# Masked cross-attention, then kNN attention weighted by spherical offset features

A Trainium2 kernel in Tile, and a series of changes to it. Each change is traced through the code, then its result is given.

Per batch the kernel runs eight-head attention over 64-token chunks with a masked residual and normalization, finds 30 nearest neighbours per point, turns neighbour offsets into spherical features, and passes these through three batch-normalized layers to weight a neighbour sum. `step(s)` interleaves the work of several tiles and batches, and `plan` and `do` place per-batch functions at whole and half steps. `features` is a generator that `turn` advances one segment per call; its `f_` and `h_` scratch tiles have one buffer per tag in `p1`. Features travel through the DRAM tiles `sph_d`, where `clear` fills the two spare rows of each 32-row group and `fetch` later reads the whole tile. Tile accesses give the semaphores between engines, and `written_order` adds dependencies that keep each engine's instructions in traced order.

## The inputs

The reference program's inputs, by name, type and shape:

~~~text
x: float32 [32, 128, 1024]
ctx_4096: float32 [32, 128, 1024]
mask_Bx1x4096_ff1: float32 [32, 1, 1024]
L0_xattn_W_in: float32 [384, 128]
L0_xattn_b_in: float32 [384]
L0_xattn_W_out: float32 [128, 128]
L0_xattn_b_out: float32 [128]
L1_xattn_W1: float32 [6, 6]
L1_xattn_g1: float32 [6]
L1_xattn_b1: float32 [6]
L1_xattn_W2: float32 [3, 6]
L1_xattn_g2: float32 [3]
L1_xattn_b2: float32 [3]
L1_xattn_W3: float32 [1, 3]
L1_xattn_g3: float32 [1]
L1_xattn_b3: float32 [1]
~~~

## The kernel

This version passes the check below. Parts that the changes do not touch are left out, as marked.

~~~python
import math
from contextlib import ExitStack, contextmanager
import concourse.bass as bass
import concourse.tile as tile
from concourse import mybir
from concourse.masks import make_identity
from concourse._compat import with_exitstack
F32 = mybir.dt.float32
U32 = mybir.dt.uint32
I32 = mybir.dt.int32
BF16 = mybir.dt.bfloat16
F16 = mybir.dt.float16
AF = mybir.ActivationFunctionType
ALU = mybir.AluOpType
AX = mybir.AxisListType
P = 128
HEADS = 8
CHUNK = 64
KNN = 30
EPS = 1e-5
TINY = 1e-20
NEG = -1e9
OFF = 1536.0
SLOPE = 0.2
GONE = -3.0e38
PI = math.pi
LN_EXP = "natural_log_exp_and_others"
@contextmanager
def written_order(tc):
    block = tc.nc.cur_bb
    traced = block.bb.instructions
    last = traced[-1]
    yield
    assert tc.nc.cur_bb is block
    start = next(k for k in reversed(range(len(traced))) if traced[k] is last) + 1
    before = {}
    for i in traced[start:]:
        if i.engine in before:
            tc.add_manual_dep(
# ... lines 40 to 48 left out
def kernel_body(ctx: ExitStack, tc: tile.TileContext, aps: dict, out: bass.AP):
    nc = tc.nc
    x_d, ctx_d, mask_d = aps["x"], aps["ctx_4096"], aps["mask_Bx1x4096_ff1"]
    B, C, T = x_d.shape
    assert C == P and T == 1024
    NJ = T // P
    NH = T // 512
    NCH = T // CHUNK
    E = NJ * KNN
    SL = 32
    DH = C // HEADS
    const = ctx.enter_context(tc.tile_pool(name="const", bufs=1))
    cx_first = const.tile([P, T], F32, tag="cx_first", name="cx_first")
    nc.sync.dma_start(cx_first, ctx_d[0])
    dram = ctx.enter_context(tc.tile_pool(name="dram", bufs=1, space=bass.MemoryType.DRAM))
    ident = const.tile([P, P], F32, tag="ident", name="ident")
    make_identity(nc, ident)
    identb = const.tile([P, P], BF16, tag="identb", name="identb")
    nc.vector.tensor_copy(identb, ident)
    neghalf = const.tile([P, 3], F32, tag="neghalf", name="neghalf")
    nc.vector.memset(neghalf, -0.5)
    avg = const.tile([P, P], F32, tag="avg", name="avg")
    nc.vector.memset(avg, 1.0 / P)
    ones3 = const.tile([P, P], BF16, tag="ones3", name="ones3")
# ... lines 73 to 82 left out
    neg3 = const.tile([P, 1], F32, tag="neg3", name="neg3")
# ... lines 84 to 89 left out
    pi = const.tile([P, 4], I32, tag="pi", name="pi")
# ... lines 91 to 93 left out
    pf = const.tile([P, 8], F32, tag="pf", name="pf")
# ... lines 95 to 100 left out
    less_p = const.tile([P, 1], F32, tag="less_p", name="less_p")
    nc.vector.tensor_scalar_mul(less_p, pcol, -1.0)
    less_lo = const.tile([P, 1], F32, tag="less_lo", name="less_lo")
    nc.vector.tensor_scalar_mul(less_lo, lo_p, -1.0)
    own2 = const.tile([P, NJ, 2, 2], F16, tag="own2", name="own2")
# ... lines 106 to 112 left out
    def column(name, value):
        t = const.tile([P, 1], F32, tag=name, name=name)
        nc.vector.memset(t, value)
        return t
# ... lines 117 to 120 left out
    ident1 = const.tile([P, P], F16, tag="ident1", name="ident1")
    nc.vector.tensor_copy(ident1, ident)
    ident8 = const.tile([P, P], F16, tag="ident8", name="ident8")
    nc.vector.tensor_scalar_mul(ident8, ident, -8.0)
    offs = const.tile([P, 1], F32, tag="offs", name="offs")
    nc.vector.memset(offs, 8.0 * OFF)
    nc.vector.memset(offs[0:SL], -OFF)
    sel = const.tile([P, 4, 3], F32, tag="sel", name="sel")
# ... lines 129 to 138 left out
    win = const.tile([P, 3 * C], F32, tag="win", name="win")
    nc.sync.dma_start(win, aps["W_inT"])
    wout = const.tile([P, C], F32, tag="wout", name="wout")
    nc.sync.dma_start(wout, aps["W_outT"])
    cols = const.tile([P, 5], F32, tag="cols", name="cols")
    b_in = aps["L0_xattn_b_in"]
    for i in range(3):
        nc.sync.dma_start(cols[:, i : i + 1], b_in[i * C : (i + 1) * C].unsqueeze(1))
    nc.sync.dma_start(cols[:, 3:4], aps["L0_xattn_b_out"].unsqueeze(1))
    nc.vector.tensor_scalar_mul(cols[:, 4:5], cols[:, 0:1], 1.0 / math.sqrt(DH))
    bk, bv, bo, bq = cols[:, 1:2], cols[:, 2:3], cols[:, 3:4], cols[:, 4:5]
    def spread(name, n):
        t = const.tile([P, n], F32, tag=name, name=name)
        w = aps[f"L1_xattn_{name}"]
        if len(w.shape) == 2:
            w = w.rearrange("a b -> (a b)")
        nc.sync.dma_start(t, w.partition_broadcast(P))
        return t
    w1 = spread("W1", 36).rearrange("p (j f) -> p j f", f=6)
# ... lines 158 to 160 left out
    wm = const.tile([P, 6, 1], F32, tag="wm", name="wm")
    nc.vector.tensor_reduce(wm, w1[:, :, 3:6], AX.X, ALU.add)
    nc.vector.tensor_scalar_mul(wm, wm, -1.0 / 3.0)
    we = const.tile([P, 6, 3], F32, tag="we", name="we")
    nc.vector.tensor_add(we, w1[:, :, 0:3], w1[:, :, 3:6])
    nc.vector.tensor_add(we, we, wm.to_broadcast([P, 6, 3]))
    NQ = 40
    NR = P * E // NQ
    assert NR * NQ == P * E and NR % 2 == 0 and NR // 2 <= 512
    def places(name, groups, channels):
        t = const.tile([P, groups, channels, 10], F32, tag=name, name=name)
        nc.gpsimd.memset(t, 0.0)
        nc.gpsimd.affine_select(
            out=t, in_=t, compare_op=ALU.not_equal, fill=1.0, base=0,
            pattern=[[-P // groups, groups], [-10, channels], [-1, 10]], channel_multiplier=1,
        )
        own = const.tile([P, channels], F32, tag=f"{name}_c", name=f"{name}_c")
        nc.vector.tensor_reduce(own, t.rearrange("p r c q -> p c r q"), AX.XY, ALU.add)
        own_q = const.tile([P, 10], F32, tag=f"{name}_q", name=f"{name}_q")
        nc.vector.tensor_reduce(own_q, t.rearrange("p r c q -> p q (r c)"), AX.X, ALU.add)
        return t, own, own_q
    at3, own_c, own_q3 = places("at3", 4, 3)
    _, own_n, own_q6 = places("at6", 2, 6)
    own_q = const.tile([P, 4, 10], F32, tag="own_q", name="own_q")
    nc.vector.tensor_reduce(own_q, at3.rearrange("p r c q -> p r q c"), AX.X, ALU.add)
    def of_channel(name, own, w, n):
        t = const.tile(list(w.shape), F32, tag=f"{name}_t", name=f"{name}_t")
        c = const.tile([P, n], F32, tag=name, name=name)
        nc.vector.tensor_mul(t, w, own.unsqueeze(1).to_broadcast(list(w.shape)))
        nc.vector.tensor_reduce(c, t, AX.X, ALU.add)
        return c
    def matrix(name, own, own_q, w, n, width):
        m = const.tile([P, width], F32, tag=name, name=name)
        nc.vector.memset(m, 0.0)
        nc.vector.tensor_mul(
            m[:, 0 : 10 * n].rearrange("p (n q) -> p n q", q=10),
            own_q.unsqueeze(1).to_broadcast([P, n, 10]),
            of_channel(f"{name}_w", own, w, n).unsqueeze(2).to_broadcast([P, n, 10]),
        )
        return m
    PAIRS = ((0, 1), (0, 2), (1, 2))
    kv = const.tile([P, 6, 6], F32, tag="kv", name="kv")
    tot = const.tile([P, 6, 1], F32, tag="tot", name="tot")
# ... lines 204 to 217 left out
    mx3 = const.tile([P, 64], F32, tag="mx3", name="mx3")
# ... lines 219 to 223 left out
    avg_c = const.tile([P, 4, 32], F32, tag="avg_c", name="avg_c")
# ... lines 225 to 231 left out
    avg_h = const.tile([P, P], F32, tag="avg_h", name="avg_h")
# ... lines 233 to 238 left out
    def root(pool, dst, v, shape, tag):
        rc = pool.tile(shape, F32, tag=f"{tag}_rc", name=f"{tag}_rc")[0 : dst.shape[0]]
        nc.scalar.activation(dst, v, AF.Sqrt)
        nc.vector.reciprocal(rc, dst)
        nc.vector.tensor_mul(rc, rc, v)
        nc.vector.tensor_add(rc, rc, dst)
        nc.vector.tensor_scalar_mul(dst, rc, 0.5)
    x1_d = [dram.tile([P, T], F32, tag=f"x1_{b}", name=f"x1_{b}") for b in range(B)]
    xt_d = [dram.tile([P, T], F32, tag=f"xt_{b}", name=f"xt_{b}") for b in range(B)]
    sph_d = [dram.tile([P, NR], F32, tag=f"sph_{b}", name=f"sph_{b}") for b in range(B)]
    z_d = [dram.tile([P * E], F32, tag=f"z_{b}", name=f"z_{b}") for b in range(B)]
    hl_d = [
        [dram.tile([2 * SL, P], BF16, tag=f"hl_{b}_{j}", name=f"hl_{b}_{j}") for j in range(NJ)]
        for b in range(B)
    ]
    nb_d = [
        dram.tile([4, 2 * SL, NJ, 32], BF16, tag=f"nb_{b}", name=f"nb_{b}") for b in range(B)
    ]
    st1 = const.tile([P, 6, B, 6], F32, tag="st1", name="st1")
    with ExitStack() as part:
        p1 = part.enter_context(tc.tile_pool(name="p1", bufs=1))
        p2 = part.enter_context(tc.tile_pool(name="p2", bufs=2))
        p3 = part.enter_context(tc.tile_pool(name="p3", bufs=3))
        ps_pd = part.enter_context(tc.tile_pool(name="ps_pd", bufs=2, space=bass.MemoryType.PSUM))
        ps_sc = part.enter_context(tc.tile_pool(name="ps_sc", bufs=1, space=bass.MemoryType.PSUM))
        ps_g = part.enter_context(tc.tile_pool(name="ps_g", bufs=2, space=bass.MemoryType.PSUM))
        ps_1 = part.enter_context(tc.tile_pool(name="ps_1", bufs=2, space=bass.MemoryType.PSUM))
        vxs, kxs, mb3s, nx3s, wts = [], [], [], [], []
        for j in range(NJ):
            w = p1.tile([P, 3, SL], F16, tag=f"wt{j}", name=f"wt{j}")
            nc.gpsimd.memset(w[:, 0, :], 0.0)
            nc.gpsimd.tensor_copy(w[:, 1:3, KNN:SL], own2[:, j])
            wts.append(w)
        for i in range(2):
            k = p1.tile([P, HEADS, 512], F32, tag=f"kx{i}", name=f"kx{i}")
            nc.vector.memset(k, 0.0)
            kxs.append(k)
            v = p1.tile([P, NCH, 4, 2, DH], F32, tag=f"vx{i}", name=f"vx{i}")
            nc.gpsimd.memset(v, 0.0)
            vxs.append(v)
            for name, rows in (("mb3", mb3s), ("nx3", nx3s)):
                m = p1.tile([P, T], BF16, tag=f"{name}{i}", name=f"{name}{i}")
                nc.gpsimd.memset(m, 0.0)
                rows.append(m)
        def clear(b):
            rest = sph_d[b].rearrange("(r x) n -> r x n", x=32)[:, 30:32]
            nothing = kxs[0][P - 8 : P].rearrange("p h t -> p (h t)")
            nc.sync.dma_start(rest, nothing[:, 0:NR])
        def load_ctx(b):
            if b == 0:
                cx = cx_first
            else:
                cx = p2.tile([P, T], F32, tag="cx", name=f"cx_{b}")
                nc.sync.dma_start(cx, ctx_d[b])
            per[b] = dict(cx=cx)
        def load_mask(b):
            mb = p2.tile([P, T], F32, tag="mb", name=f"mb_{b}")
            nc.sync.dma_start(mb, mask_d[b, 0].partition_broadcast(P))
            per[b].update(mb=mb)
        def load_rest(b):
            xb = p2.tile([P, T], F32, tag="xb", name=f"xb_{b}")
            nc.sync.dma_start(xb, x_d[b])
            per[b].update(xb=xb)
        def squares(b):
            cx = per[b]["cx"]
            sq = p1.tile([P, T], F32, tag="sq", name=f"sq_{b}")
            nc.scalar.activation(sq, cx, AF.Square)
            pc = ps_1.tile([P, NJ, 4], F32, tag="ps1", name=f"ps_c_{b}")
            of_lo = cx.rearrange("p (h l) -> p l h", l=NJ)
            for j in range(NJ):
                nc.tensor.transpose(pc[:, j, 0:3], of_lo[0:3, j, :], ident[0:3, 0:3])
            tf = p2.tile([P, 3, NJ], F32, tag="tf", name=f"tf_{b}")
            nc.scalar.copy(tf, pc[:, :, 0:3].rearrange("p j c -> p c j"))
            per[b].update(sq=sq, tf=tf)
        def sum_squares(b):
            sq = per[b]["sq"]
            pn = ps_1.tile([P, NJ], F32, tag="ps1", name=f"ps_n_{b}")
            for j in range(NJ):
                nc.tensor.matmul(
                    pn[:, j : j + 1], sq[:, j * P : (j + 1) * P], neghalf[:, 0:1],
                    start=True, stop=True,
                )
            nf = p1.tile([P, NJ], F32, tag="nf", name=f"nf_{b}")
            nc.scalar.copy(nf, pn)
            per[b].update(nf=nf)
        def split_squares(b):
            nf = per[b]["nf"]
            n3 = p1.tile([P, NJ, 4], BF16, tag="n3", name=f"n3_{b}")
            for i in range(3):
                nc.gpsimd.tensor_copy(n3[:, :, i], nf)
                if i < 2:
                    nc.gpsimd.tensor_sub(nf, nf, n3[:, :, i])
            per[b].update(n3=n3)
        def turn_squares(b):
            n3 = per[b]["n3"]
            pt = ps_1.tile([3, T], BF16, tag="ps1", name=f"ps_m_{b}")
            for j in range(NJ):
                nc.tensor.transpose(pt[:, j * P : (j + 1) * P], n3[:, j, 0:3], identb)
            nc.scalar.copy(nx3s[b % 2][0:3, :], pt)
        def split_channels(b):
            tp = p2.tile([P, 3, 32], BF16, tag="tp", name=f"tp_{b}", bufs=3)
            tf = per[b]["tf"]
            nc.gpsimd.memset(tp, 0.0)
            for i in range(3):
                dst = tp[:, i, 0:24].rearrange("p (c j) -> p c j", c=3)
                nc.gpsimd.tensor_copy(dst, tf)
                if i < 2:
                    nc.gpsimd.tensor_sub(tf, tf, dst)
            rel = p2.tile([P, 3, E], F32, tag="rel", name=f"rel_{b}")
            per[b].update(tp=tp, rel=rel)
        def mask_bias(b):
            for h in range(NH):
                sl = slice(h * 512, (h + 1) * 512)
                nc.gpsimd.tensor_scalar(
                    mb3s[b % 2][0:3, sl], per[b]["mb"][0:3, sl], 0.0, neg3[0:3, :],
                    ALU.is_le, ALU.mult,
                )
        def values(b):
            cx = per[b]["cx"]
            vx = vxs[b % 2]
            for g in range(NCH // 8):
                ps = ps_1.tile([P, 8, 4, DH], F32, tag="ps1", name=f"ps_v_{b}_{g}")
                for c in range(8):
                    t0 = (g * 8 + c) * CHUNK
                    for d in range(2):
                        nc.tensor.matmul(
                            ps[d * CHUNK : (d + 1) * CHUNK, c, :, :],
                            cx[:, t0 : t0 + CHUNK],
                            win[:, 2 * C : 3 * C].rearrange(
                                "p (a e f) -> p a e f", e=2, f=DH
# ... lines 369 to 375 left out
        def project(b, h):
            cx = per[b]["cx"]
            sl = slice(h * 512, (h + 1) * 512)
            qT = p2.tile([P, 512], F32, tag="qT", name=f"qT_{b}_{h}")
            ps = ps_1.tile([P, 512], F32, tag="ps1", name=f"ps_q_{b}_{h}")
            nc.tensor.matmul(ps, win[:, 0:C], cx[:, sl], start=True, stop=True)
            nc.scalar.activation(qT, ps, AF.Identity, bias=bq, scale=1.0 / math.sqrt(DH))
            kT = p2.tile([P, 512], F32, tag="kT", name=f"kT_{b}_{h}", bufs=1)
            ps = ps_1.tile([P, 512], F32, tag="ps1", name=f"ps_k_{b}_{h}")
            nc.tensor.matmul(ps, win[:, C : 2 * C], cx[:, sl], start=True, stop=True)
            nc.scalar.activation(kT, ps, AF.Identity, bias=bk)
            proj[b, h] = (qT, kT)
        def by_head(b, h):
            qT, kT = proj[b, h]
            kx = kxs[h]
            for i in range(HEADS):
                rows = slice(i * DH, (i + 1) * DH)
                nc.sync.dma_start(kx[rows, i, :], kT[rows])
            proj[b, h] = (qT, kx)
        def scores(s):
            b, h, pr = s // NJ, s % NJ // 4, s % 4
            qT, kx = proj[b, h]
            sc = ps_sc.tile([P, HEADS, CHUNK], F32, tag="sc", name=f"sc_{s}")
# ... lines 399 to 416 left out
        def exponents(s):
            sc = pairs[s]
            mx = p2.tile([P, HEADS], F32, tag="mx", name=f"mx_{s}")
            nc.vector.tensor_reduce(mx, sc, AX.X, ALU.max, negate=True)
            pr_t = p2.tile([P, HEADS, CHUNK], F32, tag="pr", name=f"pr_{s}")
            sm = p2.tile([P, HEADS, 1], F32, tag="sm", name=f"sm_{s}")
# ... lines 423 to 428 left out
        def normalize(s):
            pr_t, sm = pairs[s]
            nc.vector.reciprocal(sm, sm)
            nc.gpsimd.tensor_mul(pr_t, pr_t, sm.to_broadcast([P, HEADS, CHUNK]))
        def turned(s):
            flat = pairs[s][0].rearrange("p h k -> p (h k)")
            pt = ps_1.tile([P, 4, P], F32, tag="ps1", name=f"ps_pt_{s}")
            for hp in range(4):
                nc.tensor.transpose(pt[:, hp, :], flat[:, hp * P : (hp + 1) * P], ident)
            pairs[s] = pt
        def turned_copy(s):
            pts = p2.tile([P, 4, P], F32, tag="pts", name=f"pts_{s}")
            nc.scalar.copy(pts, pairs[s])
            pairs[s] = pts
        def attend(s):
            b, h, pr = s // NJ, s % NJ // 4, s % 4
            pts = pairs.pop(s)
            if pr == 0:
                outs[b, h] = p2.tile([P, 512], F32, tag="ots", name=f"ots_{b}_{h}")
            ot = ps_1.tile([P, P], F32, tag="ps1", name=f"ps_ot_{s}")
# ... lines 449 to 462 left out
        def attended(b, h):
            y = ps_1.tile([P, 512], F32, tag="ps1", name=f"ps_y_{b}_{h}")
            nc.tensor.matmul(y, wout, outs.pop((b, h)), start=True, stop=True)
            ys = p2.tile([P, 512], F32, tag="ys", name=f"ys_{b}_{h}", bufs=1)
            nc.scalar.activation(ys, y, AF.Identity, bias=bo)
            outs[b, h] = ys
        def residual(b, h):
            xb, mb = per[b]["xb"], per[b]["mb"]
            sl = slice(h * 512, (h + 1) * 512)
            ys = outs.pop((b, h))
            nc.gpsimd.tensor_mul(ys, ys, mb[:, sl])
            nc.gpsimd.tensor_add(xb[:, sl], xb[:, sl], ys)
        def moments1(b, h):
            xb = per[b]["xb"]
            if h == 0:
                norms[b] = p2.tile([P, NH, 6], F32, tag="lnst", name=f"lnst_{b}")
            nc.vector.bn_stats(norms[b][:, h, :], xb[:, h * 512 : (h + 1) * 512])
        def norm1(b):
            mv = p2.tile([P, 2], F32, tag="lnmv", name=f"lnmv_{b}")
            nc.vector.bn_aggr(mv, norms[b])
            sd = p2.tile([P, 1], F32, tag="lnsd", name=f"lnsd_{b}")
            nc.gpsimd.tensor_scalar(mv[:, 1:2], mv[:, 1:2], EPS, None, ALU.add)
            norms[b] = (mv, sd)
        def norm_log(b):
            mv, sd = norms[b]
            nc.scalar.activation(sd, mv[:, 1:2], AF.Ln)
        def norm_root(b):
            mv, sd = norms[b]
            nc.scalar.activation(sd, sd, AF.Exp, scale=-0.5)
        def norm_step(b):
            mv, sd = norms[b]
            rc = p2.tile([P, 1], F32, tag="lnrc", name=f"lnrc_{b}")
            nc.gpsimd.tensor_mul(rc, sd, sd)
            nc.gpsimd.tensor_mul(rc, rc, mv[:, 1:2])
            nc.gpsimd.tensor_scalar(rc, rc, -0.5, 1.5, ALU.mult, ALU.add)
            nc.gpsimd.tensor_mul(sd, sd, rc)
            nc.gpsimd.tensor_scalar(mv[:, 0:1], mv[:, 0:1], sd, -1.0, ALU.mult, ALU.mult)
        def norm4(b):
            mv, sd = norms.pop(b)
            r = per[b]["xb"]
            nc.scalar.activation(r, r, AF.Identity, bias=mv[:, 0:1], scale=sd)
            nc.sync.dma_start(x1_d[b], r)
        def transposed(b):
            r = per[b]["xb"]
            xt = p1.tile([P, T], F32, tag="xt", name=f"xt_{b}")
            for g in range(NJ // 4):
                px = ps_1.tile([P, 512], F32, tag="ps1", name=f"ps_x_{b}_{g}")
# ... lines 510 to 515 left out
                nc.scalar.copy(xt[:, g * 512 : (g + 1) * 512], px)
            nc.sync.dma_start(xt_d[b], xt)
        def distances(s):
            b, j = s // NJ, s % NJ
            cx, nx3 = per[b]["cx"], nx3s[b % 2]
            pds = []
            for h in range(NH):
                pd = ps_pd.tile([P, 512], F32, tag="pd", name=f"pd_{s}_{h}")
# ... lines 524 to 530 left out
        def distances_copy(s):
            ds = p2.tile([P, T], F32, tag="ds", name=f"ds_{s}")
            for h, pd in enumerate(near[s]):
                nc.scalar.copy(ds[:, h * 512 : (h + 1) * 512], pd)
            top = p3.tile([P, SL], F32, tag="top", name=f"top_{s}")
            idx = p3.tile([P, SL], U32, tag="idx", name=f"idx_{s}")
            near[s] = (ds, top, idx)
        def eight(s, i):
            ds, top, idx = near[s]
            sl = slice(i * 8, (i + 1) * 8)
            nc.vector.max(top[:, sl], ds)
            nc.vector.max_index(idx[:, sl], top[:, sl], ds)
            if i < 3:
                nc.vector.match_replace(ds, top[:, sl], ds, GONE)
        def split_indices(s):
            idx = near[s][2][:, 0:KNN]
            wt = wts[s % NJ][:, :, 0:KNN]
            nc.scalar.copy(wt[:, 2, :], idx)
            nc.scalar.activation(wt[:, 1, :], idx, AF.Identity, bias=near8, scale=1.0 / 8.0)
        def turn_indices(s):
            wt = wts[s % NJ].rearrange("p a s -> p (a s)")
            pt = ps_1.tile([2 * SL, P], F32, tag="ps1", name=f"ps_hl_{s}")
            nc.tensor.matmul(pt, wt[:, SL : 3 * SL], ident1, start=True, stop=False)
            nc.tensor.matmul(pt, wt[:, 0 : 2 * SL], ident8, start=False, stop=True)
            near[s] = pt
        def spread_indices(s):
            b, j = s // NJ, s % NJ
            ht = p3.tile([2 * SL, P], BF16, tag="ht", name=f"ht_{s}")
            nc.scalar.activation(ht, near[s], AF.Identity, bias=offs[0 : 2 * SL, :])
            d = hl_d[b][j]
            nc.sync.dma_start(d, ht)
            nc.sync.dma_start(
                nb_d[b].rearrange("a s j g -> s a j g")[:, :, j, :],
                ht.rearrange("s (a g) -> s a g", a=4),
            )
            hb = p2.tile([P, SL * P], BF16, tag="hb", name=f"hb_{s}")
            nc.sync.dma_start(hb, d[0:SL, :].rearrange("s n -> (s n)").partition_broadcast(P))
            lb = p3.tile([P, 8 * P], BF16, tag="lb", name=f"lb_{s}")
            for e in range(4):
                nc.sync.dma_start(
                    lb[e * 32 : (e + 1) * 32, :],
                    d[SL + e * 8 : SL + (e + 1) * 8, :]
# ... lines 573 to 576 left out
        def last_onehot(s):
            rest = near[s][0][:, 3 * 8 * P :]
            nc.scalar.activation(rest, rest, AF.Abs, bias=less_p)
            nc.scalar.activation(rest, rest, AF.Relu, bias=1.0, scale=-1.0)
        def onehot(s):
            oh, lb = near[s]
# ... lines 583 to 587 left out
            for r in range(2):
                pg = ps_g.tile([P, 512], F32, tag="g", name=f"ps_g_{s}_{r}")
# ... lines 590 to 600 left out
        def gate(s):
            passed = p2.tile([1, 1], BF16, tag="passed", name=f"passed_{s}")
            nc.gpsimd.tensor_copy(passed, gates.pop(s)[0:1, 0:1])
        def lows(s):
            lb = near[s][1]
            nc.scalar.activation(lb, lb, AF.Abs, bias=less_lo)
            nc.scalar.activation(lb, lb, AF.Relu, bias=1.0, scale=-1.0)
        def evicted(s):
            lb, pgs = near[s]
            mk = p2.tile([P, 8, P], F32, tag="mk", name=f"mk_{s}")
            for r, pg in enumerate(pgs):
                nc.scalar.copy(
                    mk[:, r * 4 : r * 4 + 4, :].rearrange("p k n -> p (k n)"), pg
                )
            near[s] = (lb, mk)
        def masked(s):
            lb, mk = near[s]
            for r in range(2):
                half = mk[:, r * 4 : r * 4 + 4, :].rearrange("p k n -> p (k n)")
                nc.gpsimd.tensor_mul(half, half, lb[:, r * 512 : (r + 1) * 512])
        def summed(s):
            mk = near[s][1]
            pr = ps_1.tile([P, SL, 3], F32, tag="psr", name=f"ps_r_{s}", bufs=1)
# ... lines 624 to 632 left out
        def found(s):
            got = p2.tile([P, SL, 3], F32, tag="got", name=f"got_{s}")
            nc.scalar.copy(got, near[s])
            near[s] = got
        def relative(s):
            b, j = s // NJ, s % NJ
            got = near.pop(s)
            nc.gpsimd.tensor_sub(
                per[b]["rel"][:, :, j * KNN : (j + 1) * KNN].rearrange("p c k -> p k c"),
                got[:, 0:KNN, :],
                got[:, KNN : KNN + 1, :].to_broadcast([P, KNN, 3]),
            )
        def features(b):
            rel = per[b]["rel"]
            ft = lambda tag: p1.tile([P, 2, E], F32, tag=f"f_{tag}", name=f"f_{tag}_{b}")
            half = lambda tag: p1.tile([P, E], F32, tag=f"h_{tag}", name=f"h_{tag}_{b}")
            V, G = nc.vector, nc.gpsimd if b < B - 1 else nc.vector
            sph = p2.tile([P, 3, E], F32, tag="sph", name=f"sph_{b}")
            sqr = p1.tile([P, 3, E], F32, tag="f_sqr", name=f"f_sqr_{b}")
            nc.scalar.activation(sqr, rel, AF.Square)
            ax, fy, ay = ft("ax"), ft("fy"), ft("ay")
            nc.scalar.activation(ax[:, 1, :], rel[:, 0, :], AF.Abs)
            nc.scalar.copy(fy[:, 0, :], rel[:, 2, :])
            nc.scalar.copy(fy[:, 1, :], rel[:, 1, :])
            nc.scalar.activation(ay, fy, AF.Abs)
            s2 = ft("s2")
            G.tensor_add(s2[:, 1, :], sqr[:, 0, :], sqr[:, 1, :])
            G.tensor_add(s2[:, 0, :], s2[:, 1, :], sqr[:, 2, :])
            yield
            vv, inv = ft("vv"), ft("inv")
            G.tensor_scalar(vv, s2, TINY, None, ALU.max)
            left = half("left")
            G.tensor_scalar(left, rel[:, 0, :], 0.0, None, ALU.is_lt)
            yield
            G.tensor_scalar(s2, s2, TINY, None, ALU.is_ge)
            yield
            nc.scalar.activation(inv, vv, AF.Ln, scale=1024.0)
            yield
            nc.scalar.activation(inv, inv, AF.Exp, scale=-0.5, bias=log_less)
            rr, d = ft("rr"), ft("d")
            G.tensor_mul(rr, vv, inv)
            G.tensor_mul(d, rr, rr)
            yield
            G.tensor_sub(d, vv, d)
            G.tensor_mul(d, d, inv)
            yield
            G.tensor_scalar(d, d, 0.5, None, ALU.mult)
            G.tensor_add(sph[:, 0, :], d[:, 0, :], rr[:, 0, :])
            G.tensor_add(ax[:, 0, :], d[:, 1, :], rr[:, 1, :])
            yield
            nc.scalar.activation(fy, fy, AF.Sign, scale=1e20, bias=nought_up)
            yield
            big, least, inv = ft("vv"), ft("rr"), ft("inv")
            V.scalar_tensor_tensor(big, ay, 0.0, ax, ALU.max, ALU.max)
            V.scalar_tensor_tensor(least, ay, -GONE, ax, ALU.min, ALU.min)
            swap = ft("d")
            G.tensor_sub(swap, ay, ax)
            G.tensor_scalar(swap, swap, 0.0, None, ALU.is_gt)
            yield
            nc.scalar.activation(inv, big, AF.Ln, bias=least_side)
            yield
            nc.scalar.activation(inv, inv, AF.Exp, scale=-1.0)
            t, e = ft("ay"), ft("ax")
            G.tensor_mul(t, least, inv)
            G.tensor_mul(e, t, big)
            yield
            G.tensor_sub(e, least, e)
            G.tensor_mul(e, e, inv)
            G.tensor_add(t, t, e)
            yield
            yield
            nc.scalar.activation(t, t, AF.Arctan)
            nc.scalar.preload_act_table_set(LN_EXP)
            yield
            turn = ft("vv")
            G.tensor_scalar(turn, t, -2.0, PI / 2, ALU.mult, ALU.add)
            G.tensor_mul(turn, turn, swap)
            G.tensor_add(t, t, turn)
            yield
            back = half("back")
            G.tensor_scalar(back, t[:, 1, :], -2.0, PI, ALU.mult, ALU.add)
            G.tensor_mul(back, back, left)
            G.tensor_add(t[:, 1, :], t[:, 1, :], back)
            G.tensor_mul(t, t, fy)
            yield
            G.tensor_mul(sph[:, 1:3, :], t, s2)
            for r in range(4):
                rows = sph_d[b][32 * r : 32 * r + 30].rearrange("(c q) n -> c (q n)", c=3)
                nc.sync.dma_start(
                    rows.rearrange("c (p e) -> p c e", e=E), sph[32 * r : 32 * r + 32]
                )
            sums = []
            for i, (u, v) in enumerate(PAIRS):
                s = p1.tile([P, E], F32, tag=f"h_s{i}", name=f"h_s{i}_{b}")
                G.tensor_add(s, sph[:, u, :], sph[:, v, :])
                sums.append(s)
            yield
            yield
            for c in range(3):
                V.bn_stats(st1[:, c, b, :], sph[:, c, :])
            yield
            for i, s in enumerate(sums):
                V.bn_stats(st1[:, 3 + i, b, :], s)
        per, proj, pairs, outs, norms, near, feats, gates = {}, {}, {}, {}, {}, {}, {}, {}
        extras = {}
        def plan(step, f, *args):
            extras.setdefault(step, []).append((f, args))
        def do(step):
            for f, args in extras.pop(step, []):
                f(*args)
        def turn(b):
            if b not in feats:
                feats[b] = features(b)
            next(feats[b], None)
        S = B * NJ
        TURNS = 20
        for b in range(B):
            t0 = b * NJ
            if b > 0:
                plan(t0 - 7, load_ctx, b)
                plan(t0 - 6, load_mask, b)
                plan(t0 + 1, load_rest, b)
                plan(t0 - 6, squares, b)
                plan(t0 - 5.5, sum_squares, b)
                plan(t0 - 5, split_squares, b)
                plan(t0 - 5, split_channels, b)
                plan(t0 - 4.5, turn_squares, b)
                plan(t0 - 4, mask_bias, b)
                plan(t0 - 3, project, b, 0)
                plan(t0 - 2.5, by_head, b, 0)
                plan(t0 - 2, values, b)
            plan(t0 + 1, project, b, 1)
            plan(t0 + 1.5, by_head, b, 1)
            for h in range(NH):
                done = t0 + 4 * h + 4
                plan(done, attended, b, h)
                plan(done + 1, residual, b, h)
                plan(done + 2, moments1, b, h)
            plan(t0 + 10.5, norm1, b)
            plan(t0 + 12, norm_log, b)
            plan(t0 + 12.5, norm_root, b)
            plan(t0 + 12.5, norm_step, b)
            plan(t0 + 13.5, norm4, b)
            plan(t0 + 14, transposed, b)
            for i in range(TURNS):
                plan(t0 + 11 + (i if b < B - 1 else i // 2) / 2, turn, b)
            plan(t0 + 3, clear, b)
        def step(s):
            now = 0 <= s < S
            past = lambda lag: 0 <= s - lag < S
            if past(2):
                last_onehot(s - 2)
            if now and s > 0:
                exponents(s)
            if past(1):
                split_indices(s - 1)
            if 0 <= s and s + 1 < S:
                distances(s + 1)
            if past(1):
                turn_indices(s - 1)
                spread_indices(s - 1)
            if now:
                eight(s, 0)
            if past(1):
                turned(s - 1)
            if 0 <= s and s + 1 < S:
                distances_copy(s + 1)
            if past(1):
                turned_copy(s - 1)
            if past(2):
                lows(s - 2)
                onehot(s - 2)
                gate(s - 2)
            if past(3):
                masked(s - 3)
            if past(1):
                attend(s - 1)
            if past(4):
                found(s - 4)
                relative(s - 4)
            if now:
                eight(s, 1)
                if s == 0:
                    exponents(s)
            do(s - 0.5)
            if s + 1 < S and s >= 0:
                scores(s + 1)
            if past(2):
                evicted(s - 2)
            if past(3):
                summed(s - 3)
            if now:
                eight(s, 2)
                normalize(s)
            do(s)
            if now:
                eight(s, 3)
# ... lines 830 to 849 left out
    epool = ctx.enter_context(tc.tile_pool(name="epool", bufs=1))
    Z = epool.tile([P, B, E], F32, tag="Z", name="Z")
    def lrelu(dst, src, a, s, i):
        nc.scalar.activation(
            dst, src, AF.Identity, bias=s[:, i : i + 1], scale=a[:, i : i + 1]
        )
        nc.vector.scalar_tensor_tensor(dst, dst, SLOPE, dst, ALU.mult, ALU.max)
    with ExitStack() as part:
        q1 = part.enter_context(tc.tile_pool(name="q1", bufs=1))
        q2 = part.enter_context(tc.tile_pool(name="q2", bufs=2))
        ps_q = part.enter_context(tc.tile_pool(name="ps_q", bufs=3, space=bass.MemoryType.PSUM))
        small = lambda name, n: q1.tile([P, n], F32, tag=name, name=name)
        def moments(layer, n, stats, rows, mean_of):
            name = f"bn{layer}"
            mv = q1.tile([P, n, 2], F32, tag=f"{name}mv", name=f"{name}mv")
            for i in range(n):
                nc.vector.bn_aggr(mv[0:rows, i, :], stats[0:rows, i, :, :])
            M = mean_of.shape[-1]
            m, v, vs = small(f"{name}m", n), small(f"{name}v", n), small(f"{name}vs", n)
            pm = ps_q.tile([P, 2, 512], F32, tag="ps_h", name=f"{name}pm")[:, 0, 0:n]
# ... lines 870 to 875 left out
            pv = ps_q.tile([P, 2, 512], F32, tag="ps_h", name=f"{name}pv")[:, 0, 0:n]
# ... lines 877 to 879 left out
        def norm(layer, n, m, v, g, be):
            name = f"bn{layer}"
            M = m.shape[0]
            out_pool = epool if layer == 2 else q1
            a = out_pool.tile([P, n], F32, tag=f"{name}a", name=f"{name}a")[0:M]
            s = out_pool.tile([P, n], F32, tag=f"{name}s", name=f"{name}s")[0:M]
# ... lines 886 to 893 left out
        def first():
            m, v = moments(0, 6, st1, P, avg)
            t = q1.tile([P, 6], F32, tag="m1t", name="m1t")
            mean, var = small("m1mean", 1), small("m1var", 1)
            nc.vector.tensor_mul(t[:, 0:3], we_n, m[:, 0:3])
            nc.vector.tensor_reduce(mean, t[:, 0:3], AX.X, ALU.add)
            nc.vector.tensor_mul(t, kv_n, v)
            nc.vector.tensor_reduce(var, t, AX.X, ALU.add)
            nc.vector.tensor_scalar_max(var, var, 0.0)
            return mean, var
        st2 = q1.tile([P, 1, 2 * B, 6], F32, tag="st2", name="st2")
        st3 = q1.tile([P, 1, B, 6], F32, tag="st3", name="st3")
        L2 = q1.tile([P, B, NR], F32, tag="L2", name="L2")
        half = NR // 2
        feat, hidden, second_ps = {}, {}, {}
        def fetch(b):
            feat[b] = q2.tile([P, NR], F32, tag="F", name=f"F_{b}", bufs=6)
            nc.sync.dma_start(feat[b], sph_d[b])
        def leaky(h, src, a, s):
            nc.scalar.activation(h, src, AF.Identity, bias=s, scale=a)
            nc.vector.scalar_tensor_tensor(h, h, SLOPE, h, ALU.mult, ALU.max)
        TURNS = [(r, (r + w) % 2) for w in range(2) for r in range(4)]
        def first_layer(b):
            x = feat.pop(b)
            pss = [
                ps_q.tile([P, 2, 512], F32, tag="ps_h", name=f"ps_h_{b}_{k}") for k in range(2)
            ]
            for r, i in TURNS:
                rows = slice(32 * r, 32 * r + 30)
                nc.tensor.matmul(
# ... lines 924 to 927 left out
            for k, ps in enumerate(pss):
                h = q2.tile([P, NR], F32, tag=f"h{k}", name=f"h_{b}_{k}", bufs=3)
                leaky(h.rearrange("p (i r) -> p i r", i=2), ps[:, :, 0:half], a1, s1)
                hidden[b].append(h)
        def second_layer(b):
            ps = ps_q.tile([P, 2, 512], F32, tag="ps_l", name=f"ps_l_{b}", bufs=1)
            hs = hidden.pop(b)
            for r, i in TURNS:
                rows = slice(64 * (r % 2), 64 * (r % 2) + 64)
                nc.tensor.matmul(
                    ps[32 * r : 32 * r + 32, i, 0:half],
                    mx2[rows], hs[r // 2][rows, i * half : (i + 1) * half],
                    start=True, stop=True,
                )
            nc.scalar.copy(L2[:, b, :].rearrange("p (i r) -> p i r", i=2), ps[:, :, 0:half])
        def stats2(b):
            for i in range(2):
                nc.vector.bn_stats(
                    st2[:, 0, 2 * b + i, :], L2[:, b, i * half : (i + 1) * half]
                )
        def third_in(b):
            x = L2[:, b, :]
            leaky(x, x, a2, s2)
        def third_layer(b):
            ps = ps_q.tile([P, 2, 512], F32, tag="ps_h", name=f"ps_z_{b}")[:, 0, :]
# ... lines 953 to 957 left out
            z = q2.tile([P, half], F32, tag="z", name=f"zz_{b}", bufs=5)
# ... lines 959 to 961 left out
            for i in range(2):
                nc.sync.dma_start(rows[i], z[i * 64 : i * 64 + NQ])
        def by_point(b):
            nc.sync.dma_start(Z[:, b, :], z_d[b].rearrange("(p e) -> p e", e=E))
        def stats3(b):
            nc.vector.bn_stats(st3[:, 0, b, :], hidden.pop(b))
# ... lines 968 to 991 left out
    r1 = ctx.enter_context(tc.tile_pool(name="r1", bufs=1))
    r2 = ctx.enter_context(tc.tile_pool(name="r2", bufs=2))
    r3 = ctx.enter_context(tc.tile_pool(name="r3", bufs=3))
    ps_s = ctx.enter_context(tc.tile_pool(name="ps_s", bufs=5, space=bass.MemoryType.PSUM))
    ps_a = ctx.enter_context(tc.tile_pool(name="ps_a", bufs=2, space=bass.MemoryType.PSUM))
    ihi = r1.tile([P, 4, 1, 32], BF16, tag="ihi", name="ihi")
# ... lines 998 to 1001 left out
    ilo = r1.tile([P, 1, NJ], BF16, tag="ilo", name="ilo")
# ... lines 1003 to 1007 left out
    for i in range(2):
        t = r1.tile([P, NJ, SL], F32, tag=f"pad{i}", name=f"pad{i}")
        nc.gpsimd.memset(t, 0.0)
        pads.append(t)
    for i in range(3):
        t = r1.tile([P, 4, 3, 32, NJ], BF16, tag=f"apart{i}", name=f"apart{i}")
        (nc.vector if i else nc.gpsimd).memset(t, 0.0)
        apart.append(t)
    def weights(b):
        hi = r2.tile([P, NJ, 32], BF16, tag="hi", name=f"hi_{b}")
        co = r2.tile([P, NJ, 32], BF16, tag="co", name=f"co_{b}")
        for a in range(4):
            rows = slice(a * 32, (a + 1) * 32)
            nc.sync.dma_start(hi[rows], nb_d[b][a, 0:SL])
            nc.sync.dma_start(co[rows], nb_d[b][a, SL : 2 * SL])
        yield
        eq = r2.tile([P, NJ * 32, NJ], BF16, tag="eq", name=f"eq_{b}")
        nc.vector.tensor_tensor(
# ... lines 1026 to 1031 left out
        lrelu(z, z, a3, s3, 0)
        yield
        zk = z.rearrange("p (j k) -> p j k", k=KNN)
        m = r2.tile([P, NJ, 1], F32, tag="am", name=f"am_{b}")
        nc.vector.tensor_reduce(m, zk, AX.X, ALU.max)
        nc.vector.tensor_sub(zk, zk, m.to_broadcast([P, NJ, KNN]))
        nc.scalar.activation(z, z, AF.Exp)
        yield
        nc.vector.tensor_reduce(m, zk, AX.X, ALU.add)
        nc.vector.reciprocal(m, m)
        pad = pads[b % 2]
        nc.vector.tensor_mul(pad[:, :, 0:KNN], zk, m.to_broadcast([P, NJ, KNN]))
        at = r2.tile([P, NJ * 32], F32, tag="at", name=f"at_{b}")
        nc.vector.transpose(at, pad.rearrange("p j k -> p (j k)"))
        ap = r2.tile([P, 3, NJ * 32, NJ], BF16, tag="ap", name=f"ap_{b}")
        for i in range(3):
            yield
            nc.scalar.copy(ap[:, i], at.unsqueeze(2).to_broadcast([P, NJ * 32, NJ]))
            if i < 2:
# ... lines 1051 to 1053 left out
    def build(t):
# ... lines 1055 to 1060 left out
        bc = r3.tile([P, 3, 32, NJ], BF16, tag="bc", name=f"bc_{t}")
# ... lines 1062 to 1066 left out
        for a in range(4):
            rows = slice(a * 32, (a + 1) * 32)
            nc.sync.dma_start(bm[rows, a], bc[rows])
        h32 = r3.tile([P, 1, 32, 32], BF16, tag="h32", name=f"h32_{t}")
        nc.scalar.copy(h32[:, 0], hi[:, j, :].unsqueeze(2).to_broadcast([P, 32, 32]))
        yield
        oh = r3.tile([P, 32, 4, 32], BF16, tag="oh", name=f"oh3_{t}")
        nc.vector.tensor_tensor(
# ... lines 1075 to 1080 left out
    def load1(b):
        xb = r2.tile([P, T], F32, tag="x1", name=f"x1r_{b}")
        nc.sync.dma_start(xb, x1_d[b])
        xt = r2.tile([P, NJ, C], F32, tag="xt", name=f"xtr_{b}")
        nc.sync.dma_start(xt.rearrange("p j c -> p (j c)"), xt_d[b])
        return xb, xt
    def product(b, h):
        xt = loaded[b][1]
        al = sums.pop((b, h)).rearrange("p n (l a) -> p l n a", a=4)
        acc = ps_a.tile([P, 4, 32, 4], F32, tag="acc", name=f"acc_{b}_{h}")
        for l in range(NJ):
# ... lines 1092 to 1098 left out
            if l == NJ - 1:
                closing.append((b, h, acc))
            yield
    def finish(b, h, acc):
        xb = loaded[b][0]
        xs = xb[:, h * 512 : (h + 1) * 512].rearrange("p (c a g) -> p c a g", c=4, a=4)
        nc.vector.tensor_add(xs, xs, acc.rearrange("p c g a -> p c a g"))
        if h == NH - 1:
            nc.sync.dma_start(out[b], xb)
    loaded = {0: load1(0)}
    NT = B * NJ
# ... lines 1110 to 1114 left out
    for t in range(NT):
        b, j = t // NJ, t % NJ
        h, c = j // 4, j % 4
        if c == 0:
# ... lines 1119 to 1122 left out
            sums[b, h] = r2.tile([P, P, 32], F32, tag="al", name=f"al_{b}_{h}")
# ... lines 1124 to 1132 left out
        for u in range(2):
            ps = ps_s.tile([P, 16, 32], F32, tag="pss", name=f"pss_{t}_{u}")
# ... lines 1135 to 1159 left out
def kernel(**inputs):
# ... lines 1161 to 1170 left out
    for name, a in given.items():
        a = _np.ascontiguousarray(a)
        arrays[f"in_{name}_dram"] = a
        aps[name] = nc.dram_tensor(
            f"in_{name}_dram", a.shape, _mybir.dt.from_np(a.dtype), kind="ExternalInput"
        ).ap()
    out = nc.dram_tensor("out_0_dram", given["x"].shape, F32, kind="ExternalOutput").ap()
# ... lines 1178 to 1182 left out
~~~

## The check

Each version is built for the chip and then run in the instruction-level simulator with its race detector on. The run must end, and the outputs must be finite and agree with the reference within bounds. A version can fail by a data race (a PSUM bank conflict among them), a semaphore race, a deadlock, NaN or inf, wrong values, a read of memory that it has not written, or a refusal by the build. The simulator fills memory that was never written with NaN and refuses most reads of bytes that still belong to an earlier tile. Tile gives a tile its slot at its first write; tiles of one tag take their slots in the order in which the code first writes them, while other ready work may be reordered; a deadlock over slots is found when the kernel is built.

## Change 1, to the kernel above

~~~diff
--- before.py
+++ after.py
@@ -280,10 +280,11 @@
                 m = p1.tile([P, T], BF16, tag=f"{name}{i}", name=f"{name}{i}")
                 nc.gpsimd.memset(m, 0.0)
                 rows.append(m)
+        nothing = p1.tile([8, NR], F32, tag="nothing", name="nothing")
+        nc.gpsimd.memset(nothing, 0.0)
         def clear(b):
             rest = sph_d[b].rearrange("(r x) n -> r x n", x=32)[:, 30:32]
-            nothing = kxs[0][P - 8 : P].rearrange("p h t -> p (h t)")
-            nc.sync.dma_start(rest, nothing[:, 0:NR])
+            nc.sync.dma_start(rest, nothing)
         def load_ctx(b):
             if b == 0:
                 cx = cx_first
~~~

The change gives `clear` its zeros from a new `p1` tile, `nothing`, set once by a `gpsimd` memset, in place of a slice of `kxs[0]`. Two things are to be checked: whether `p1` still fits in SBUF with `NR` more floats per partition, and whether the eight rows of `nothing` are zeroed before the DMA and match `rest` in shape and order.

`NR` is P * E // NQ = 128 * 240 / 40 = 768, so `nothing` takes 3,072 bytes, reserved on every partition although eight are used. The tiles printed for `p1`, `p2` and `p3`, each padded to a multiple of 32 bytes and times its buffers, come to 189,280 bytes, and the printed `const` tiles to some 16,300. The Trainium skill's page "SBUF — State Buffer" gives about 208 KiB usable, or 212,992 bytes. With the new tile the sum is about 208,600, so the printed tiles fit, with a little over 4,000 bytes left for the tiles in the lines left out.

`nc.gpsimd.memset(nothing, 0.0)` stands before the steps and names the whole tile, so all eight rows become zero. The DMA in `clear` reads that tile, and this read after a write gets a semaphore from GpSimd to the sync queue. `rest` is 4 groups by rows 30:32 by 768 elements, which is 8 rows of 768 like the source. Every value is zero, so which row meets which cannot matter. Each later `clear` only reads `nothing`, so the batches need no order among themselves.

Verdict: it passes the check.

Result: the version passed the check.

## Change 2, to the kernel above

~~~diff
--- before.py
+++ after.py
@@ -700,7 +700,6 @@
             G.tensor_mul(e, e, inv)
             G.tensor_add(t, t, e)
             yield
-            yield
             nc.scalar.activation(t, t, AF.Arctan)
             nc.scalar.preload_act_table_set(LN_EXP)
             yield
~~~

The change removes one of the two yields before the `AF.Arctan` activation in `features`, so that segment and all later ones come one turn earlier. Two things are to be checked: whether `t` is complete when Arctan reads it and `LN_EXP` is active again before the next Ln or Exp, and whether the turn left over after `features(b)` ends has no effect.

`t` is last written by `G.tensor_add(t, t, e)`, just before the yield that stays. Arctan reads the same tile, so the tracked read-after-write makes ScalarE wait for that add, however many turns lie between. `nc.scalar.preload_act_table_set(LN_EXP)` follows Arctan with no yield between, so no planned `AF.Ln` or `AF.Exp` is traced between the two. The Trainium skill's page "ScalarE: Activation LUTs" adds that the compiler back end puts a load before every activation that needs one. Both tables are therefore right.

With 18 yields there are 19 segments. Call 18 runs the last `V.bn_stats` and ends the generator; call 19 reaches `next(feats[b], None)`, which returns `None`. `feats` still holds `b`, so no second generator starts. All six columns of `st1` are written.

The single-buffered tiles also end sooner. `G.tensor_mul(sph[:, 1:3, :], t, s2)` moves from call 16 at t0 + 19 to call 15 at t0 + 18.5, ahead of the start of `features(b + 1)` at t0 + 19, so the `f_` slots come free in order.

Verdict: it passes the check.

Result: the version passed the check.

## Change 3, to the kernel above

~~~diff
--- before.py
+++ after.py
@@ -776,7 +776,6 @@
             plan(t0 + 14, transposed, b)
             for i in range(TURNS):
                 plan(t0 + 11 + (i if b < B - 1 else i // 2) / 2, turn, b)
-            plan(t0 + 3, clear, b)
         def step(s):
             now = 0 <= s < S
             past = lambda lag: 0 <= s - lag < S
~~~

The change drops the planned call of `clear`, so nothing writes zeros to rows 30 and 31 of each 32-row group of `sph_d[b]`. Two things are to be checked: whether the matmuls of `first_layer` read only rows of `F` that `features` has filled, and whether the DMA in `fetch` reads only bytes of `sph_d[b]` that an earlier DMA has written.

`features` stores through `sph_d[b][32 * r : 32 * r + 30]` for r from 0 to 3, which is 4 * 30 = 120 rows. `first_layer` forms `rows = slice(32 * r, 32 * r + 30)` for its matmuls, the same 120 rows. The range that the layer works on is therefore filled.

`fetch` issues `nc.sync.dma_start(feat[b], sph_d[b])`, and both sides are `[P, NR]`: 128 rows of 128 * 240 / 40 = 768 floats. The store covers 120 of those rows. Rows 30 and 31 of each group, eight in all, were the target of `clear`, whose `rest` is the `30:32` slice, and that call is no longer planned. `sph_d[b]` is a DRAM tile of the kernel's own, so those eight rows still hold the simulator's NaN fill when the DMA reads them.

The copy would take NaN out of `sph_d[b]` and into `F`, and a version fails by NaN or by a read of memory that it has not written. On a chip the DMA would move leftover bytes into partitions that `rows` skips, so only the simulator's rule is broken.

Verdict: it produces NaN or inf.

Result: the version produced NaN or inf.

~~~text
NonfiniteError: sph_0_321 has 6144 nan elements, 6.25%
~~~
